# A change to a kernel

A Trainium2 kernel in raw Bass. Each change is traced through the code before it is run; then its result is given, and at the end why.

## The inputs

From the reference program:

~~~python
kernel_name = 'mk_seq_postln_d1_jaxref_r8_d5901f'
_drawn_inputs = setup_inputs
def setup_inputs(seed: int=0):
    np.random.seed(seed)
    _w = jnp.asarray
    def _L0_attn_setup():
        import jax, jax.numpy as jnp
        import numpy as np
        import math
        B, T, C = (2, 256, 256)
        NH, L = (16, 128)
        key = jax.random.key(seed)
        ks = jax.random.split(key, 7)
        s = 0.02
        return {'x': jax.random.normal(ks[0], (B, T, C), dtype=jnp.float32), 'W_lat': jax.random.normal(ks[1], (C, L), dtype=jnp.float32) * s, 'b_lat': jnp.zeros((L,), dtype=jnp.float32), 'W_d': jax.random.normal(ks[2], (C, NH * L), dtype=jnp.float32) * s, 'b_d': jnp.zeros((NH * L,), dtype=jnp.float32), 'W_proj': jax.random.normal(ks[3], (NH * L, C), dtype=jnp.float32) * s, 'b_proj': jnp.zeros((C,), dtype=jnp.float32)}
    _L0_attn_in = _L0_attn_setup()
    def _L0_ffn_setup():
        import jax, jax.numpy as jnp
        import numpy as np
        B, S, D, DFF = (4, 512, 256, 1024)
        CAPACITY_FACTOR = 0.5
        K = int(CAPACITY_FACTOR * S)
        key = jax.random.key(seed)
        ks = jax.random.split(key, 5)
        hidden_states = jax.random.normal(ks[0], (B, S, D), dtype=jnp.float32)
        router_weight = jax.random.normal(ks[1], (D,), dtype=jnp.float32) * 0.02
        router_bias = jnp.zeros((1,), dtype=jnp.float32)
        w1 = jax.random.normal(ks[2], (D, DFF), dtype=jnp.float32) * (1.0 / np.sqrt(D))
        b1 = jnp.zeros((DFF,), dtype=jnp.float32)
        w2 = jax.random.normal(ks[3], (DFF, D), dtype=jnp.float32) * (1.0 / np.sqrt(DFF))
        b2 = jnp.zeros((D,), dtype=jnp.float32)
        return {'hidden_states': hidden_states, 'router_weight': router_weight, 'router_bias': router_bias, 'w1': w1, 'b1': b1, 'w2': w2, 'b2': b2}
    _L0_ffn_in = _L0_ffn_setup()
    _d = {'L0_attn_x': _L0_attn_in['x'], 'L0_attn_W_lat': _L0_attn_in['W_lat'], 'L0_attn_b_lat': _L0_attn_in['b_lat'], 'L0_attn_W_d': _L0_attn_in['W_d'], 'L0_attn_b_d': _L0_attn_in['b_d'], 'L0_attn_W_proj': _L0_attn_in['W_proj'], 'L0_attn_b_proj': _L0_attn_in['b_proj'], 'L0_ffn_router_weight': _L0_ffn_in['router_weight'], 'L0_ffn_router_bias': _L0_ffn_in['router_bias'], 'L0_ffn_w1': _L0_ffn_in['w1'], 'L0_ffn_b1': _L0_ffn_in['b1'], 'L0_ffn_w2': _L0_ffn_in['w2'], 'L0_ffn_b2': _L0_ffn_in['b2']}
    _x0 = _d['L0_attn_x']
    _d['L0_attn_x'] = jax.random.normal(jax.random.fold_in(jax.random.key(seed), 1), (2, 512, 256), dtype=_x0.dtype)
    del _x0
    return _d
def setup_inputs(seed=0):
    import zlib
    import numpy as np
    out = dict(_drawn_inputs(seed))
    spreads = {'L0_attn_b_lat': (0.0, 0.1),
     'L0_attn_b_d': (0.0, 2.0),
     'L0_attn_b_proj': (0.0, 0.1),
     'L0_ffn_b1': (0.0, 0.596),
     'L0_ffn_b2': (0.0, 0.411)}
    factors = {'L0_attn_W_d': 6.639}
    for name, (base, spread) in spreads.items():
        noise = np.random.default_rng([zlib.crc32(name.encode()), seed]).standard_normal(out[name].shape)
        drawn = base * np.exp(spread * noise) if base else spread * noise
        out[name] = jnp.asarray(drawn.astype(out[name].dtype))
    for name, factor in factors.items():
        out[name] = (out[name] * factor).astype(out[name].dtype)
    return out
~~~

## The kernel

This version passes the check below. Parts that the changes do not touch are left out, as marked.

~~~python
import math
from contextlib import ExitStack
import concourse.bass as bass
from concourse import mybir
F32 = mybir.dt.float32
F32R = mybir.dt.float32r
BF16 = mybir.dt.bfloat16
ACT = mybir.ActivationFunctionType
ALU = mybir.AluOpType
AX_X = mybir.AxisListType.X
P = 128
BATCH, SEQ, DIM = 2, 512, 256
HEADS, LAT = 16, 128
FFN = 1024
KEEP = SEQ // 2
TILES = SEQ // P
CH = DIM // P
FCH = FFN // P
RCH = KEEP // P
UNITS = BATCH * HEADS
SCALE = 1.0 / math.sqrt(LAT)
EPS = 1e-5
MASKED = -1.0e38
# ... lines 24 to 31 stand in the diff
        def sb(name, shape, dt=F32, stack=top):
            return stack.enter_context(nc.sbuf_tensor(name, shape, dt))
        def sem(name):
            return top.enter_context(nc.semaphore(name))
        x1 = sb("x1", [P, BATCH * TILES, DIM])
        W2_AT = CH * FFN
        WF_COLS = W2_AT + FCH * DIM
# ... lines 39 to 44 left out
        earlier = sb("earlier", [P, P], BF16)
        iota_row = sb("iota_row", [P, KEEP])
        iota_col = sb("iota_col", [P, RCH])
        B_LAT, B_ONE, BIASES = HEADS, HEADS + 1, HEADS + 1 + FCH
        bias_rows = sb("bias_rows", [BIASES, P])
        bias_cols = sb("bias_cols", [P, BIASES])
# ... lines 51 to 57 left out
        sums = sb("sums", [P, 2, TILES])
        rinv = sb("rinv", [P, 2, TILES])
# ... lines 60 to 76 left out
        selT = sb("selT", [P, BATCH, RCH, SEQ], F32R)
        bank = [top.enter_context(nc.psum_tensor(f"bank{i}", [P, 512], F32)) for i in range(6)]
        ps_s3, ps_s2, ps_s10, ps_t0, ps_t1, ps_qy = bank
        ps_out = top.enter_context(nc.psum_tensor("ps_out", [P, TILES, DIM], F32))
        def sems(name):
            return [sem(f"{name}{b}") for b in range(BATCH)]
        x_in, wd_in, wp_in = sems("x_in"), sems("wd_in"), sems("wp_in")
        wlat_in, bias_in, rows_in, w1_in, w2_in = (sem(n) for n in ("wlat_in", "bias_in", "rows_in", "w1_in", "w2_in"))
        filled, ident_done, consts = sem("filled"), sem("ident_done"), sem("consts")
# ... lines 86 to 101 stand in the diff
            sems(n) for n in ("stats_done", "aggr_done", "var_done", "rstd_done", "ln_done"))
        dots_done, score_done, score_turned, score_row_done = (
            sems(n) for n in ("dots_done", "score_done", "score_turned", "score_row_done"))
# ... lines 105 to 110 left out
        hid_ready, gelu_done, hid_hi_done, hid_split = (
            sems(n) for n in ("hid_ready", "gelu_done", "hid_hi_done", "hid_split"))
        net_ready, net_hi_done, net_split = (
            sems(n) for n in ("net_ready", "net_hi_done", "net_split"))
        scattered, sum_done, stored = sems("scattered"), sems("sum_done"), sems("stored")
        def wait(eng, s, value):
            if not isinstance(value, int) or value > 0:
                eng.wait_ge(s, value)
        att = ExitStack()
        x_nat = sb("x_nat", [P, BATCH * TILES, DIM], F32, att)
        wlat_raw = sb("wlat_raw", [P, CH, LAT], F32, att)
        wlat_hi, wlat_lo = sb("wlat_hi", [P, CH, LAT], F32R, att), sb("wlat_lo", [P, CH, LAT], F32R, att)
        xT_hi = [sb(f"xT_hi{b}", [P, CH, SEQ], F32R, att) for b in range(BATCH)]
        xT_lo = [sb(f"xT_lo{b}", [P, CH, SEQ], F32R, att) for b in range(BATCH)]
# ... lines 125 to 142 stand in the diff
        xs_lo = sb("xs_lo", [P, BATCH, CH, KEEP], F32R)
        hid = sb("hid", [P, FCH, KEEP])
        gelu_first = sb("gelu_first", [P, 1])
        hid_hi = sb("hid_hi", [P, BATCH, FCH, KEEP], F32R)
        hid_lo = sb("hid_lo", [P, BATCH, FCH, KEEP], F32R)
        net_hi = sb("net_hi", [P, BATCH, RCH, DIM], F32R)
# ... lines 149 to 158 stand in the diff
            def live(self, k):
                return 0 <= self.fixed + k < UNITS
            def batch(self, k):
                return (self.fixed + k) // HEADS
            def place(self, k):
                return (self.fixed + k) % 2
            def use(self, k):
                return self.turn + (self.fixed + k) // 2
            def head(self, k):
# ... lines 168 to 170 left out
        def periods(eng, body):
            p = -1
            for first, times in LOOPS + [(LAST, 0)]:
                for q in range(p, first):
                    body(Period(q, q, 0))
                if times:
                    with eng.Fori(0, times) as i:
# ... lines 178 to 184 stand in the diff
        WF_PERIODS = [17, 18, 19, 20, 22, 23, 24, 25]
# ... lines 186 to 193 stand in the diff
            return (ps_s3, ps_s2)[c][:, 0:KEEP]
        ps_kT = ps_out[:, 0:2, :].rearrange("p a d -> p (a d)")
        ps_k = ps_out[:, 2:4, :].rearrange("p a d -> p (a d)")
        block = top.enter_context(nc.Block())
        @block.sync
        def _(sp):
            wd = W_d.rearrange("(c p) n -> p c n", p=P)
            def load_wd(unit, place, head, batch):
                wait(sp, wd_split, unit - 1)
                sp.dma_start(wd_raw[place][:], wd[:, :, bass.ds(head * LAT, LAT)]).then_inc(wd_in[place], 16)
            def load_wp(unit, place, head):
                wait(sp, wp_split, unit - 1)
                sp.dma_start(wp_raw[place][:], W_proj[bass.ds(head * LAT, LAT), :]).then_inc(wp_in[place], 16)
# ... lines 207 to 209 left out
            sp.dma_start(bias_rows[0:HEADS, :], b_d.rearrange("(h l) -> h l", l=LAT)).then_inc(bias_in, 16)
            sp.dma_start(bias_rows[B_LAT:B_LAT + 1, :], b_lat.rearrange("(a l) -> a l", a=1)).then_inc(bias_in, 16)
            sp.dma_start(bias_rows[B_ONE:B_ONE + FCH, :], b1.rearrange("(f l) -> f l", l=P)).then_inc(bias_in, 16)
# ... lines 213 to 216 left out
            for dst, src in ((bproj_all, b_proj), (b2_all, b2), (rw_all, router_w), (rb_all, router_b)):
                n = src.shape[0]
                sp.dma_start(dst[:], src.rearrange("(a n) -> a n", a=1).broadcast_to([P, n])).then_inc(rows_in, 16)
# ... lines 220 to 238 left out
        def _(pe):
            def product(dst, left, right, first=True, last=True, check=False):
                (lh, ll), (rh, rl) = left, right
                pe.matmul(dst, lh, rh, start=first, stop=False, skip_group_check=check)
                pe.matmul(dst, lh, rl, start=False, stop=False, skip_group_check=check)
                return pe.matmul(dst, ll, rh, start=False, stop=last, skip_group_check=check)
            def turn_x(b):
# ... lines 246 to 251 stand in the diff
                    last.then_inc(x_turned, 1)
            def project_k(b):
                pe.wait_ge(wlat_split, 1)
                if b:
                    pe.wait_ge(kT_done, b)
                for c in range(CH):
                    pe.wait_ge(x_split, CH * b + c + 1)
                    last = product(ps_kT, (wlat_hi[:, c, :], wlat_lo[:, c, :]),
                                   (xT_hi[b][:, c, :], xT_lo[b][:, c, :]), c == 0, c == CH - 1)
                last.then_inc(kT_ready, 1)
            def turn_k(b):
                pe.wait_ge(kT_done, b + 1)
                if b:
                    pe.wait_ge(k_split, b)
                for j in range(TILES):
                    last = pe.transpose(ps_k[:, j * P:(j + 1) * P], kT[b][:, j * P:(j + 1) * P], ident[:, :])
                last.then_inc(k_turned, 1)
            pe.wait_ge(ident_done, 1)
            turn_x(0)
            pe.wait_ge(bias_in, 48)
            pe.transpose(ps_s2[:, 0:BIASES], bias_rows[:, :], ident[0:BIASES, 0:BIASES]).then_inc(bias_turned, 1)
            project_k(0)
            pe.wait_ge(wd_split, 1)
            for c in range(CH):
                last = product(ps_qy[:, :], (wd_hi[0][:, c, :], wd_lo[0][:, c, :]),
# ... lines 277 to 304 stand in the diff
                wait(pe, pt_lo_done, p * 3 - (3, 4, 2)[n])
                if n == 1 and at.fixed - 1 in (AT_TURN, AT_RANK_ROW, AT_RANK):
                    pe.wait_ge({AT_TURN: score_row_done, AT_RANK_ROW: rank_row_done, AT_RANK: rank_done}[at.fixed - 1][0], 1)
                if at.fixed == 1 and n < CH:
                    pe.wait_ge(x_split, CH + n + 1)
                a = 0
                for i in tiles:
                    for j in range(i, TILES):
                        last = pe.transpose(dst[:, a:a + P], p_tile(s, j)[:, i * P:(i + 1) * P], ident[:, :])
                        a += P
                last.then_inc(pt_ready, 1)
            def queries(at):
                b, s = at.batch(1), at.place(1)
                wait(pe, wd_split, at.p + 2)
                wait(pe, y_lo_done, at.p - 1)
                for c in range(CH):
                    last = product(ps_qy[:, :], (wd_hi[s][:, c, :], wd_lo[s][:, c, :]),
                                   (xT_hi[b][:, c, :], xT_lo[b][:, c, :]), c == 0, c == CH - 1)
                last.then_inc(q_ready, 1)
            def project(at):
                b, s = at.batch(-2), at.place(-2)
                head = at.fixed - 2 - b * HEADS
                wait(pe, wp_split, at.p - 1)
                wait(pe, y_lo_done, at.p - 1)
                if head == 0:
                    if b:
                        pe.wait_ge(out_taken, 2 * b)
                    else:
                        pe.wait_ge(k_split, BATCH)
                        pe.wait_ge(kT_done, BATCH)
                for j in range(TILES):
                    t = slice(j * P, (j + 1) * P)
                    last = product(ps_out[:, j, :], (yT_hi[:, t], yT_lo[:, t]), (wp_hi[s][:, :], wp_lo[s][:, :]),
                                   head == 0 and j % 2 == 0, head == HEADS - 1, True)
                    if j == 1 and at.fixed == LAST - 1:
                        last.then_inc(proj_half, 1)
                last.then_inc(proj_done, 1)
            def values(at):
# ... lines 343 to 357 stand in the diff
                    last = pe.transpose(dst[:, j * P:(j + 1) * P], score[:, b, j:j + 1].to_broadcast([P, P]), ident[:, :])
                last.then_inc(score_turned[b], 1)
            def rank_cols(b, dst):
                pe.wait_ge(compared[b], 3 * TILES - 1)
                for j in range(TILES):
                    for i in range(TILES):
                        pe.matmul(dst[:, j:j + 1], beats[:, i, j * P:(j + 1) * P], ones_bf[:, 0:1],
                                  start=(i == 0), stop=False)
                    last = pe.matmul(dst[:, j:j + 1], ties[:, j, :], ones_bf[:, 0:1], start=False, stop=True)
                last.then_inc(rank_ready[b], 1)
            def rank_rows(b, dst):
                for j in range(TILES):
                    pe.matmul(dst[:, :], ones_bf[:, :], beats[:, j, :], start=(j == 0), stop=False)
                for j in range(TILES):
                    last = pe.matmul(dst[:, j * P:(j + 1) * P], ones_bf[:, :], ties[:, j, :], start=False,
                                     stop=(j == TILES - 1))
                last.then_inc(rank_row_ready[b], 1)
            def gather(b):
                pe.wait_ge(x1_split[b], 2)
# ... lines 377 to 383 stand in the diff
                        t, cs = b * TILES + j, slice(c * P, (c + 1) * P)
                        pe.matmul(chosen_bank(c), x1_hi[:, t, cs], sel[:, t, :], start=(j == 0), stop=False,
                                  skip_group_check=True)
                        last = pe.matmul(chosen_bank(c), x1_lo[:, t, cs], sel[:, t, :], start=False,
                                         stop=(j == TILES - 1), skip_group_check=True)
                        if j == TILES - 1:
                            last.then_inc(gathered[b], 1)
            def hidden(b, fs):
                for f in fs:
                    if f == 0:
                        pe.wait_ge(xs_split[b], CH)
# ... lines 395 to 410 stand in the diff
                for r in range(RCH):
# ... lines 412 to 426 stand in the diff
                    pe.wait_ge(rank_done[1], 1)
                    pe.wait_ge(rank_row_done[1], 1)
                else:
                    pe.wait_ge(sum_done[0], TILES)
                for q in range(RCH):
                    pe.wait_ge(net_split[b], q + 1)
                    for j in range(TILES):
                        dst = (ps_t0, ps_t1)[j // 2][:, (j % 2) * DIM:(j % 2 + 1) * DIM]
                        one = selT[:, b, q, j * P:(j + 1) * P]
                        pe.matmul(dst, one, net_hi[:, b, q, :], start=(q == 0 and j % 2 == 0), stop=False,
                                  skip_group_check=True)
                        last = pe.matmul(dst, one, net_lo[:, b, q, :], start=False, stop=(q == RCH - 1),
                                         skip_group_check=True)
# ... lines 440 to 447 stand in the diff
                if at.live(0):
                    scores(at, (3, 2))
                if at.live(1) and at.fixed >= 0:
                    queries(at)
                if at.live(0):
# ... lines 453 to 455 left out
                if at.live(-1):
                    turn(at, 2)
                if at.live(-2):
                    if at.fixed == LAST - 1:
                        hidden(0, range(0, 2))
                    project(at)
# ... lines 462 to 469 stand in the diff
                if at.fixed == AT_TURN:
                    turn_scores(0, ps_t1)
                if at.fixed == AT_RANK:
                    rank_cols(0, ps_t1)
# ... lines 474 to 486 stand in the diff
            hidden(1, range(FCH))
            for r in range(RCH):
                net_out(1, r)
            scatter(1)
        @block.scalar
        def _(act):
# ... lines 493 to 499 stand in the diff
                    act.wait_ge(x_turned, CH * b + c + 1)
                    act.copy(xT_hi[b][:, c, :], (ps_t0, ps_t1)[c][:, :]).then_inc(x_hi_done, 1)
            def kT_high(b):
                act.wait_ge(kT_done, b + 1)
# ... lines 504 to 515 stand in the diff
                    wait(act, negmax_done, at.p * 4 + (4 - j if j > 1 else 4))
                    act.activation(p_tile(s, j), score_bank[j], ACT.Exp, bias=negmax[:, s, j:j + 1],
# ... lines 518 to 525 stand in the diff
                    wait(act, y_ready, p - 1)
                    wait(act, proj_done, p - 2)
                    act.copy(yT_hi[:, :], ps_qy[:, :]).then_inc(y_hi_done, 1)
                if at.fixed - 1 == AT_TURN:
                    row_of_scores(0, ps_t1)
                if at.fixed - 1 == AT_RANK:
# ... lines 532 to 539 stand in the diff
                    turned(at, 1)
                if at.live(0):
                    wait(act, pt_ready, p * 3 - 3)
# ... lines 543 to 558 stand in the diff
                if at.fixed == UNITS - 1:
                    act.wait_ge(consts, CONSTS)
# ... lines 561 to 563 left out
            def x1_high(b):
                for half in range(2):
                    t = slice(b * TILES + 2 * half, b * TILES + 2 * half + 2)
                    act.wait_ge(ln_done[b], 2 * half + 2)
                    act.copy(x1_hi[:, t, :], x1[:, t, :]).then_inc(x1_hi_done[b], 1)
            def row_of_scores(b, src):
                act.wait_ge(score_turned[b], 1)
                if b:
                    act.wait_ge(compared[0], 3 * TILES - 1)
                act.copy(score_row[:, :], src[:, :]).then_inc(score_row_done[b], 1)
                act.activation(half_tanh[:, b, :], score[:, b, :], ACT.Tanh, bias=0.0, scale=0.5).then_inc(tanh_done[b], 1)
            def row_of_ranks(b, src):
# ... lines 576 to 578 left out
                act.copy(rank_row[:, :], src[:, :]).then_inc(rank_row_done[b], 1)
            def col_of_ranks(b, src):
                act.wait_ge(rank_ready[b], 1)
                if b:
# ... lines 583 to 596 stand in the diff
                    act.copy(xs_hi[:, b, c, :], chosen_bank(c)).then_inc(xs_hi_done[b], 1)
            def net_high(b, r):
# ... lines 599 to 628 stand in the diff
                                  ALU.add).then_inc(kT_done, 1)
            def kT_low(b):
                dve.wait_ge(kT_hi_done, b + 1)
# ... lines 632 to 642 stand in the diff
            kT_bias(0)
# ... lines 644 to 649 stand in the diff
                                  bproj_all[:, :].unsqueeze(1).broadcast_to([P, TILES, DIM]),
                                  ALU.add).then_inc(x1_started, 1)
            def maxima(at, js):
                s = at.place(0)
                for j in js:
                    if j:
                        wait(dve, scores_ready, at.p * 3 + {3: 1, 2: 2, 1: 3}[j])
                    dve.tensor_reduce(negmax[:, s, j:j + 1], score_bank[j], AX_X, ALU.max,
# ... lines 658 to 666 stand in the diff
                    wait(dve, y_hi_done, p - 1)
                    dve.tensor_tensor(yT_lo[:, :], ps_qy[:, :], yT_hi[:, :].bitcast(F32),
                                      ALU.subtract).then_inc(y_lo_done, 1)
                if at.live(0):
                    maxima(at, (3, 2))
# ... lines 672 to 698 stand in the diff
                if at.fixed == HEADS + 1:
                    for half in range(2):
# ... lines 701 to 722 left out
            def take_out(b, half):
                dve.wait_ge(*((proj_half, 1) if b and half == 0 else (proj_done, (b + 1) * HEADS)))
                dve.wait_ge(x1_started, b + 1)
                t = slice(b * TILES + 2 * half, b * TILES + 2 * half + 2)
                dve.tensor_tensor(x1[:, t, :], ps_out[:, 2 * half:2 * half + 2, :], x1[:, t, :],
                                  ALU.add).then_inc(out_taken, 1)
            def layernorm_stats(b, which, half):
                k = which * BATCH + b
                tiles = range(2 * half, 2 * half + 2)
# ... lines 732 to 838 left out
        def _(pool):
            def split(hi, lo, src, hi_done, split_done, number):
                pool.tensor_tensor(hi, src, zero[:, 0:src.free_size()].rearrange("p (a c) -> p a c", a=src.shape[1]) if len(src.shape) == 3 else
                                   zero[:, 0:src.free_size()], ALU.add).then_inc(hi_done, 1)
                wait(pool, hi_done, number + 1)
                pool.tensor_tensor(lo, src, hi.bitcast(F32), ALU.subtract).then_inc(split_done, 1)
            def split_wd(unit, place, use):
                wait(pool, wd_in[place], (use + 1) * 16)
                wait(pool, q_ready, unit - 1)
# ... lines 848 to 858 left out
            pool.wait_ge(filled, 4)
            pool.affine_select(out=mask_bf[:, :], in_=mask_bf[:, :], compare_op=ALU.is_ge, fill=MASKED, base=0,
# ... lines 861 to 868 stand in the diff
                if at.live(2):
                    split_wd(at.p + 2, at.place(2), at.use(2))
                if at.live(-1):
                    s = at.place(-1)
                    wait(pool, wp_in[s], (at.use(-1) + 1) * 16)
                    wait(pool, proj_done, at.p - 2)
                    split(wp_hi[s][:], wp_lo[s][:], wp_raw[s][:], wp_hi_done, wp_split, at.p - 1)
                if at.fixed == 1:
                    pool.memset(ones_bf[:, :], 1.0).then_inc(consts, 1)
                    pool.iota(iota_row[:, :], pattern=[[1, KEEP]], base=0, channel_multiplier=0,
                              allow_small_or_imprecise_dtypes=True).then_inc(consts, 1)
                    pool.iota(iota_col[:, :], pattern=[[P, RCH]], base=0, channel_multiplier=1,
                              allow_small_or_imprecise_dtypes=True).then_inc(consts, 1)
                    pool.memset(minus_half[:, :], -0.5).then_inc(consts, 1)
                    pool.memset(ones_row[:, :], 1.0).then_inc(consts, 1)
# ... lines 884 to 945 left out
~~~

## The check

Each version is built for the chip and then run in the instruction-level simulator with its race detector on. The run must end, and the outputs must be finite and agree with the reference within bounds. A version can fail by a data race, a semaphore race, a deadlock, NaN or inf, wrong values, a read of memory that it has not written, or a refusal by the build. The simulator fills memory that was never written with NaN and refuses most reads of bytes that still belong to an earlier tile.

## Change 1, to the kernel above

~~~diff
--- before.py
+++ after.py
@@ -24,8 +24,8 @@
 MIN_N = 256
 P_OFF = [P * (j * (j + 1) // 2) for j in range(TILES)]
 P_COLS = P * TILES * (TILES + 1) // 2
-PT_OFF = {3: P, 2: 2 * P, 1: 4 * P, 0: 7 * P}
-PT_COLS = 11 * P
+PT_OFF = {2: 0, 1: 2 * P, 0: 5 * P}
+PT_COLS = 9 * P
 def mk_layer_kernel(nc, x, W_lat, b_lat, W_d, b_d, W_proj, b_proj, router_w, router_b,
                     w1, b1, w2, b2, out):
     with ExitStack() as top:
@@ -86,16 +86,20 @@
         bias_turned, bias_done = sem("bias_turned"), sem("bias_done")
         wlat_hi_done, wlat_split = sem("wlat_hi_done"), sem("wlat_split")
         x_turned, x_hi_done, x_split, x1_started = sem("x_turned"), sem("x_hi_done"), sem("x_split"), sem("x1_started")
-        kT_ready, kT_done, kT_hi_done, kT_split = sem("kT_ready"), sem("kT_done"), sem("kT_hi_done"), sem("kT_split")
-        k_turned, k_hi_done, k_split = sem("k_turned"), sem("k_hi_done"), sem("k_split")
+        kT_ready, kT_done, kT_hi_done, kT_first_done, kT_split = (
+            sem(n) for n in ("kT_ready", "kT_done", "kT_hi_done", "kT_first_done", "kT_split"))
+        k_turned, k_last_done, k_hi_done, k_split = (
+            sem(n) for n in ("k_turned", "k_last_done", "k_hi_done", "k_split"))
         wd_hi_done, wd_split = sem("wd_hi_done"), sem("wd_split")
         wp_hi_done, wp_split = sem("wp_hi_done"), sem("wp_split")
         wf_hi_done, wf_split = sem("wf_hi_done"), sem("wf_split")
-        q_ready, q_hi_done, q_lo_done = sem("q_ready"), sem("q_hi_done"), sem("q_lo_done")
+        q_ready, q_first_done, q_hi_done, q_lo_done = (
+            sem(n) for n in ("q_ready", "q_first_done", "q_hi_done", "q_lo_done"))
         scores_ready, negmax_done, exp_done, rinv_done = (
             sem(n) for n in ("scores_ready", "negmax_done", "exp_done", "rinv_done"))
         norm_act, norm_dve = sem("norm_act"), sem("norm_dve")
-        pt_ready, pt_hi_done, pt_lo_done = sem("pt_ready"), sem("pt_hi_done"), sem("pt_lo_done")
+        pt_ready, pt_last_done, pt_hi_done, pt_lo_done = (
+            sem(n) for n in ("pt_ready", "pt_last_done", "pt_hi_done", "pt_lo_done"))
         y_ready, y_hi_done, y_lo_done = sem("y_ready"), sem("y_hi_done"), sem("y_lo_done")
         proj_done, proj_half, out_taken = sem("proj_done"), sem("proj_half"), sem("out_taken")
         stats_done, aggr_done, var_done, rstd_done, ln_done = (
@@ -125,18 +129,22 @@
         kT = [sb(f"kT{b}", [P, SEQ], F32, att) for b in range(BATCH)]
         kT_hi = [sb(f"kT_hi{b}", [P, SEQ], F32R, att) for b in range(BATCH)]
         kT_lo = [sb(f"kT_lo{b}", [P, SEQ], F32R, att) for b in range(BATCH)]
-        k_hi = [sb(f"k_hi{b}", [P, TILES, LAT], F32R, att) for b in range(BATCH)]
-        k_lo = [sb(f"k_lo{b}", [P, TILES, LAT], F32R, att) for b in range(BATCH)]
+        kT_first = [sb(f"kT_first{b}", [P, P], F32, att) for b in range(BATCH)]
+        k_hi = [sb(f"k_hi{b}", [P, TILES - 1, LAT], F32R, att) for b in range(BATCH)]
+        k_lo = [sb(f"k_lo{b}", [P, TILES - 1, LAT], F32R, att) for b in range(BATCH)]
+        k_last = [sb(f"k_last{b}", [P, LAT], F32, att) for b in range(BATCH)]
         wd_raw = [sb(f"wd_raw{s}", [P, CH, LAT], F32, att) for s in range(2)]
         wd_hi = [sb(f"wd_hi{s}", [P, CH, LAT], F32R, att) for s in range(2)]
         wd_lo = [sb(f"wd_lo{s}", [P, CH, LAT], F32R, att) for s in range(2)]
         wp_raw = [sb(f"wp_raw{s}", [P, DIM], F32, att) for s in range(2)]
         wp_hi = [sb(f"wp_hi{s}", [P, DIM], F32R, att) for s in range(2)]
         wp_lo = [sb(f"wp_lo{s}", [P, DIM], F32R, att) for s in range(2)]
+        qT_first = [sb(f"qT_first{s}", [P, P], F32, att) for s in range(2)]
         qT_hi = [sb(f"qT_hi{s}", [P, SEQ], F32R, att) for s in range(2)]
         qT_lo = [sb(f"qT_lo{s}", [P, SEQ], F32R, att) for s in range(2)]
         yT_hi, yT_lo = sb("yT_hi", [P, SEQ], F32R, att), sb("yT_lo", [P, SEQ], F32R, att)
         probs = [sb(f"probs{s}", [P, P_COLS], F32, att) for s in range(2)]
+        pT_last = sb("pT_last", [P, P], F32, att)
         pT_hi, pT_lo = sb("pT_hi", [P, PT_COLS], F32R, att), sb("pT_lo", [P, PT_COLS], F32R, att)
         att.close()
         xs_hi = sb("xs_hi", [P, BATCH, CH, KEEP], F32R)
@@ -149,10 +157,10 @@
         net_lo = sb("net_lo", [P, BATCH, RCH, DIM], F32R)
         def p_tile(s, j):
             return probs[s][:, P_OFF[j]:P_OFF[j] + (j + 1) * P]
-        score_bank = {3: ps_s3[:, :], 2: ps_s2[:, 0:384], 1: ps_s10[:, MIN_N:2 * MIN_N], 0: ps_s10[:, 0:P]}
-        turns = [([0], ps_t0, slice(PT_OFF[0], PT_OFF[0] + 4 * P)),
-                 ([1], ps_t1, slice(PT_OFF[1], PT_OFF[1] + 3 * P)),
-                 ([3, 2], ps_t0, slice(PT_OFF[3], PT_OFF[3] + 3 * P))]
+        score_bank = {3: ps_s3[:, :], 2: ps_s2[:, 0:3 * P], 1: ps_s10[:, 2 * P:4 * P], 0: ps_s10[:, 0:P]}
+        turns = [([0], ps_t0, ps_t0[:, :], slice(PT_OFF[0], PT_OFF[0] + 4 * P)),
+                 ([1], ps_t1, ps_t1[:, 0:3 * P], slice(PT_OFF[1], PT_OFF[1] + 3 * P)),
+                 ([3, 2], ps_t0, ps_t0[:, P:3 * P], slice(PT_OFF[2], PT_OFF[2] + 2 * P))]
         class Period:
             def __init__(self, p, fixed, turn):
                 self.p, self.fixed, self.turn = p, fixed, turn
@@ -178,7 +186,7 @@
                         for q in range(first, first + 2):
                             body(Period(i * 2 + q, q, i))
                 p = first + 2 * times
-        CONSTS = 10
+        CONSTS = 8
         (AT_STATS, AT_APPLY, AT_SCORE, AT_TURN, AT_COMPARE, AT_COMPARE_2, AT_RANK, AT_RANK_ROW,
          AT_SELECT_T) = range(HEADS + 2, HEADS + 11)
         AT_SELECT = AT_RANK_ROW
@@ -186,8 +194,9 @@
         WF_PART = WF_COLS // len(WF_PERIODS)
         def x1_of(b):
             return x1[:, b * TILES:(b + 1) * TILES, :]
+        hidden_banks = [ps_s10, ps_s3, ps_s2, ps_qy]
         def hidden_bank(f):
-            return (ps_s10, ps_s2, ps_qy, ps_s10)[f // 2][:, (f % 2) * KEEP:(f % 2 + 1) * KEEP]
+            return hidden_banks[f % len(hidden_banks)][:, 0:KEEP]
         def net_bank(b, r):
             return ps_out[:, 2 * r + b, :]
         def chosen_bank(c):
@@ -246,6 +255,8 @@
                 pe.wait_ge(x_in[b], 32 if b == 0 else 16)
                 for c in range(CH):
                     dst = (ps_t0, ps_t1)[c]
+                    if b:
+                        pe.wait_ge(x_split, c + 1)
                     for j in range(TILES):
                         last = pe.transpose(dst[:, j * P:(j + 1) * P],
                                             x_nat[:, b * TILES + j, c * P:(c + 1) * P], ident[:, :])
@@ -277,28 +288,33 @@
                                (xT_hi[0][:, c, :], xT_lo[0][:, c, :]), c == 0, c == CH - 1)
             last.then_inc(q_ready, 1)
             turn_k(0)
-            pe.wait_ge(consts, 4)
-            pe.wait_ge(kT_split, 1)
+            turn_x(1)
+            pe.wait_ge(consts, 2)
             pe.wait_ge(bias_done, 1)
             def scores(at, js):
                 p, b, s = at.p, at.batch(0), at.place(0)
-                if at.fixed == HEADS and js[0] == TILES - 1:
-                    pe.wait_ge(kT_split, 2)
+                if at.fixed == b * HEADS:
+                    pe.wait_ge(kT_split, b + 1)
+                    pe.wait_ge(kT_first_done, b + 1)
                 for j in js:
-                    n = max((j + 1) * P, MIN_N)
-                    dst = {3: ps_s3[:, :], 2: ps_s2[:, 0:384], 1: ps_s10[:, MIN_N:], 0: ps_s10[:, 0:MIN_N]}[j]
+                    n = (j + 1) * P
+                    dst = score_bank[j]
                     if j == 3:
                         wait(pe, q_lo_done, p + 1)
+                        wait(pe, q_first_done, p + 1)
                     if j:
                         wait(pe, exp_done, p * 4 - {3: 3, 2: 2, 1: 0}[j])
                     t = slice(j * P, (j + 1) * P)
-                    product(dst, (qT_hi[s][:, t], qT_lo[s][:, t]), (kT_hi[b][:, 0:n], kT_lo[b][:, 0:n]), last=False)
+                    if j:
+                        product(dst, (qT_hi[s][:, t], qT_lo[s][:, t]), (kT_hi[b][:, 0:n], kT_lo[b][:, 0:n]), last=False)
+                    else:
+                        pe.matmul(dst, qT_first[s][:, :], kT_first[b][:, :], start=True, stop=False)
                     last = pe.matmul(dst[:, t], ident_bf[:, :], mask_bf[:, :], start=False, stop=True)
                     if j != 1:
                         last.then_inc(scores_ready, 1)
             def turn(at, n):
                 p, s = at.p, at.place(-1)
-                tiles, dst, _ = turns[n]
+                tiles, dst, _, _ = turns[n]
                 if n == 0:
                     wait(pe, norm_act, p)
                     wait(pe, norm_dve, p * 3)
@@ -343,15 +359,16 @@
                 p, b = at.p, at.batch(-1)
                 if at.fixed - 1 == b * HEADS:
                     pe.wait_ge(k_split, b + 1)
+                    pe.wait_ge(k_last_done, b + 1)
                 wait(pe, q_lo_done, p + 2 if at.live(1) else UNITS)
-                for i, ready in ((0, 1), (1, 2), (2, 3), (3, 3)):
-                    if i < 3:
-                        wait(pe, pt_lo_done, p * 3 - 3 + ready)
-                    n = max((TILES - i) * P, MIN_N)
-                    a = PT_OFF[i] + (TILES - i) * P - n
-                    last = product(ps_qy[:, SEQ - n:], (k_hi[b][:, i, :], k_lo[b][:, i, :]),
-                                   (pT_hi[:, a:a + n], pT_lo[:, a:a + n]), i == 0, i == TILES - 1)
-                last.then_inc(y_ready, 1)
+                for i in range(TILES - 1):
+                    wait(pe, pt_lo_done, p * 3 - 2 + i)
+                    n = (TILES - i) * P
+                    t = slice(PT_OFF[i], PT_OFF[i] + n)
+                    product(ps_qy[:, SEQ - n:], (k_hi[b][:, i, :], k_lo[b][:, i, :]),
+                            (pT_hi[:, t], pT_lo[:, t]), i == 0, False)
+                wait(pe, pt_last_done, p)
+                pe.matmul(ps_qy[:, SEQ - P:], k_last[b][:, :], pT_last[:, :], start=False, stop=True).then_inc(y_ready, 1)
             def turn_scores(b, dst):
                 pe.wait_ge(score_done[b], 1)
                 for j in range(TILES):
@@ -377,7 +394,7 @@
                 pe.wait_ge(exp_done, 4 * UNITS)
                 if b:
                     pe.wait_ge(xs_split[0], CH)
-                    pe.wait_ge(gelu_done[0], 4)
+                    pe.wait_ge(gelu_done[0], FCH)
                 for j in range(TILES):
                     pe.wait_ge(sel_done[b], j + 1)
                     for c in range(CH):
@@ -395,16 +412,15 @@
                         pe.wait_ge(wf_split, len(WF_PERIODS))
                         if b:
                             pe.wait_ge(gelu_done[0], FCH)
-                    if f == 4 and b == 0:
+                    if f == 3 and b == 0:
                         pe.wait_ge(y_lo_done, UNITS)
-                    if f == 6:
-                        pe.wait_ge(gelu_done[b], 2)
+                    if f >= len(hidden_banks):
+                        pe.wait_ge(gelu_done[b], f - len(hidden_banks) + 1)
                     for c in range(CH):
                         w = slice(c * FFN + f * P, c * FFN + (f + 1) * P)
                         last = product(hidden_bank(f), (wf_hi[:, w], wf_lo[:, w]),
                                        (xs_hi[:, b, c, :], xs_lo[:, b, c, :]), c == 0, c == CH - 1)
-                    if f % 2:
-                        last.then_inc(hid_ready[b], 1)
+                    last.then_inc(hid_ready[b], 1)
             def start_net():
                 pe.wait_ge(out_taken, 2 * BATCH)
                 pe.wait_ge(consts, CONSTS)
@@ -412,15 +428,16 @@
                     for b in range(BATCH):
                         pe.matmul(net_bank(b, r), ones_row[:, :], b2_all[0:1, :], start=(b == 0), stop=False,
                                   skip_group_check=True)
-            def net_out(b, r):
-                for f in range(FCH):
+            def net_out(b, r, fs=range(FCH)):
+                for f in fs:
                     if r == 0:
                         pe.wait_ge(hid_split[b], f + 1)
                     w = slice(W2_AT + f * DIM, W2_AT + (f + 1) * DIM)
                     t = slice(r * P, (r + 1) * P)
                     last = product(net_bank(b, r), (hid_hi[:, b, f, t], hid_lo[:, b, f, t]),
                                    (wf_hi[:, w], wf_lo[:, w]), False, f == FCH - 1, True)
-                last.then_inc(net_ready[b], 1)
+                    if f == FCH - 1:
+                        last.then_inc(net_ready[b], 1)
             def scatter(b):
                 pe.wait_ge(selT_done[b], RCH)
                 if b == 0:
@@ -440,8 +457,6 @@
                         if j % 2 and q == RCH - 1:
                             last.then_inc(scattered[b], 1)
             def period(at):
-                if at.fixed == 1:
-                    project_k(1)
                 if at.live(-1):
                     turn(at, 0)
                     turn(at, 1)
@@ -462,8 +477,7 @@
                 if at.live(-1):
                     values(at)
                 if at.fixed == 0:
-                    turn_x(1)
-                if at.fixed == 1:
+                    project_k(1)
                     turn_k(1)
                 if at.fixed in (AT_TURN, AT_RANK_ROW, AT_RANK):
                     pe.wait_ge(pt_lo_done, at.p * 3 - 1)
@@ -474,13 +488,16 @@
                 if at.fixed == AT_RANK_ROW:
                     rank_rows(0, ps_t1)
             periods(pe, period)
-            hidden(0, range(2, FCH))
+            hidden(0, range(2, 6))
             start_net()
-            net_out(0, 0)
+            hidden(0, range(6, FCH))
+            net_out(0, 0, range(0, 2))
             turn_scores(1, ps_t0)
-            net_out(0, 1)
+            net_out(0, 0, range(2, FCH))
+            net_out(0, 1, range(0, 6))
             pe.wait_ge(score_row_done[1], 1)
             rank_cols(1, ps_t0)
+            net_out(0, 1, range(6, FCH))
             rank_rows(1, ps_t1)
             gather(1)
             scatter(0)
@@ -493,7 +510,10 @@
             def split_queries(k, place, head):
                 wait(act, q_ready, k + 1)
                 wait(act, scores_ready, k * 3 - 3)
-                act.activation(qT_hi[place][:, :], ps_qy[:, :], ACT.Identity, bias=bias_cols[:, bass.ds(head, 1)],
+                bias = bias_cols[:, bass.ds(head, 1)]
+                act.activation(qT_first[place][:, :], ps_qy[:, 0:P], ACT.Identity, bias=bias,
+                               scale=1.0).then_inc(q_first_done, 1)
+                act.activation(qT_hi[place][:, P:], ps_qy[:, P:], ACT.Identity, bias=bias,
                                scale=1.0).then_inc(q_hi_done, 1)
             def x_high(b):
                 for c in range(CH):
@@ -504,12 +524,14 @@
                 act.mul(kT_hi[b][:, :], kT[b][:, :], SCALE).then_inc(kT_hi_done, 1)
             def k_high(b):
                 act.wait_ge(k_turned, b + 1)
-                act.copy(k_hi[b][:, :, :], ps_k.rearrange("p (j l) -> p j l", l=LAT)).then_inc(k_hi_done, 1)
+                act.copy(k_last[b][:, :], ps_k[:, SEQ - P:]).then_inc(k_last_done, 1)
+                act.copy(k_hi[b][:, :, :], ps_k[:, 0:SEQ - P].rearrange("p (j l) -> p j l", l=LAT)).then_inc(k_hi_done, 1)
             x_high(0)
             kT_high(0)
             act.wait_ge(bias_done, 1)
             split_queries(0, 0, 0)
             k_high(0)
+            x_high(1)
             def exps(at, js):
                 s = at.place(0)
                 for j in js:
@@ -518,8 +540,9 @@
                                    scale=1.0, accum_out=sums[:, s, j:j + 1]).then_inc(exp_done, 1)
             def turned(at, n):
                 wait(act, pt_ready, at.p * 3 - 2 + n)
-                dst = turns[n][2]
-                act.copy(pT_hi[:, dst], turns[n][1][:, 0:dst.stop - dst.start]).then_inc(pt_hi_done, 1)
+                if n == 2:
+                    act.copy(pT_last[:, :], ps_t0[:, 0:P]).then_inc(pt_last_done, 1)
+                act.copy(pT_hi[:, turns[n][3]], turns[n][2]).then_inc(pt_hi_done, 1)
             def period(at):
                 p = at.p
                 if at.live(-2):
@@ -532,8 +555,6 @@
                     col_of_ranks(0, ps_t1)
                 if at.fixed - 1 == AT_RANK_ROW:
                     row_of_ranks(0, ps_t1)
-                if at.fixed == 1:
-                    kT_high(1)
                 if at.live(-1):
                     wait(act, y_ready, p - 1)
                     turned(at, 0)
@@ -543,16 +564,16 @@
                     exps(at, (3, 2))
                 if at.live(1) and at.fixed >= 0:
                     split_queries(p + 1, at.place(1), at.head(1))
+                if at.live(0):
+                    wait(act, rinv_done, p * 2 + 1)
+                    act.mul(p_tile(at.place(0), 3), p_tile(at.place(0), 3),
+                            rinv[:, at.place(0), 3:4]).then_inc(norm_act, 1)
                 if at.live(-1):
                     turned(at, 2)
                 if at.live(0):
                     exps(at, (1, 0))
-                    wait(act, rinv_done, p + 1)
-                    act.mul(p_tile(at.place(0), 3), p_tile(at.place(0), 3),
-                            rinv[:, at.place(0), 3:4]).then_inc(norm_act, 1)
                 if at.fixed == 0:
-                    x_high(1)
-                if at.fixed == 1:
+                    kT_high(1)
                     k_high(1)
                 if at.fixed == AT_SCORE:
                     x1_high(0)
@@ -583,14 +604,20 @@
                     act.wait_ge(sel_done[0], TILES)
                 act.copy(rank[:, :], src[:, 0:TILES]).then_inc(rank_done[b], 1)
             def gelu(b, f):
-                if f % 2 == 0:
-                    act.wait_ge(hid_ready[b], f // 2 + 1)
+                act.wait_ge(hid_ready[b], f + 1)
                 if b:
                     act.wait_ge(hid_split[0], f + 1)
                 act.activation(hid[:, f, :], hidden_bank(f), ACT.Gelu_apprx_tanh,
                                bias=bias_cols[:, B_ONE + f:B_ONE + f + 1], scale=1.0).then_inc(gelu_done[b], 1)
+            def hidden_high(b, f):
                 act.wait_ge(gelu_done[b], f + 1)
                 act.copy(hid_hi[:, b, f, :], hid[:, f, :]).then_inc(hid_hi_done[b], 1)
+            def hidden_layer(b):
+                gelu(b, 0)
+                for f in range(1, FCH):
+                    gelu(b, f)
+                    hidden_high(b, f - 1)
+                hidden_high(b, FCH - 1)
             def chosen(b):
                 for c in range(CH):
                     act.wait_ge(gathered[b], c + 1)
@@ -599,30 +626,27 @@
                 act.wait_ge(net_ready[b], r + 1)
                 act.copy(net_hi[:, b, r, :], net_bank(b, r)).then_inc(net_hi_done[b], 1)
             periods(act, period)
-            for f in range(FCH):
-                gelu(0, f)
+            hidden_layer(0)
+            row_of_scores(1, ps_t0)
             x1_high(1)
-            row_of_scores(1, ps_t0)
             net_high(0, 0)
             col_of_ranks(1, ps_t0)
             row_of_ranks(1, ps_t1)
             net_high(0, 1)
             chosen(1)
-            for f in range(FCH):
-                gelu(1, f)
+            hidden_layer(1)
             for r in range(RCH):
                 net_high(1, r)
         @block.vector
         def _(dve):
             def queries_low(k, place, head):
                 wait(dve, q_hi_done, k + 1)
-                dve.scalar_tensor_tensor(qT_lo[place][:, :], ps_qy[:, :], bias_cols[:, bass.ds(head, 1)],
-                                         qT_hi[place][:, :].bitcast(F32), ALU.add, ALU.subtract).then_inc(q_lo_done, 1)
-            def x_low(b):
-                for c in range(CH):
-                    dve.wait_ge(x_hi_done, CH * b + c + 1)
-                    dve.tensor_tensor(xT_lo[b][:, c, :], (ps_t0, ps_t1)[c][:, :],
-                                      xT_hi[b][:, c, :].bitcast(F32), ALU.subtract).then_inc(x_split, 1)
+                dve.scalar_tensor_tensor(qT_lo[place][:, P:], ps_qy[:, P:], bias_cols[:, bass.ds(head, 1)],
+                                         qT_hi[place][:, P:].bitcast(F32), ALU.add, ALU.subtract).then_inc(q_lo_done, 1)
+            def x_low(b, c):
+                dve.wait_ge(x_hi_done, CH * b + c + 1)
+                dve.tensor_tensor(xT_lo[b][:, c, :], (ps_t0, ps_t1)[c][:, :],
+                                  xT_hi[b][:, c, :].bitcast(F32), ALU.subtract).then_inc(x_split, 1)
             def kT_bias(b):
                 dve.wait_ge(kT_ready, b + 1)
                 dve.tensor_scalar(kT[b][:, :], ps_kT, bias_cols[:, B_LAT:B_LAT + 1], None,
@@ -632,11 +656,13 @@
                 dve.wait_ge(kT_done, b + 1)
                 dve.scalar_tensor_tensor(kT_lo[b][:, :], kT[b][:, :], SCALE, kT_hi[b][:, :].bitcast(F32),
                                          ALU.mult, ALU.subtract).then_inc(kT_split, 1)
+                dve.tensor_scalar(kT_first[b][:, :], kT[b][:, 0:P], SCALE, None, ALU.mult).then_inc(kT_first_done, 1)
             def k_low(b):
                 dve.wait_ge(k_hi_done, b + 1)
-                dve.tensor_tensor(k_lo[b][:, :, :], ps_k.rearrange("p (j l) -> p j l", l=LAT),
+                dve.tensor_tensor(k_lo[b][:, :, :], ps_k[:, 0:SEQ - P].rearrange("p (j l) -> p j l", l=LAT),
                                   k_hi[b][:, :, :].bitcast(F32), ALU.subtract).then_inc(k_split, 1)
-            x_low(0)
+            for c in range(CH):
+                x_low(0, c)
             dve.wait_ge(bias_turned, 1)
             dve.tensor_copy(bias_cols[:, :], ps_s2[:, 0:BIASES]).then_inc(bias_done, 1)
             dve.wait_ge(bias_done, 1)
@@ -644,6 +670,7 @@
             kT_low(0)
             queries_low(0, 0, 0)
             k_low(0)
+            x_low(1, 0)
             def start_x1(b):
                 dve.wait_ge(rows_in, 64)
                 dve.tensor_tensor(x1_of(b), x_nat[:, b * TILES:(b + 1) * TILES, :],
@@ -658,9 +685,18 @@
                                       negate=True).then_inc(negmax_done, 1)
             def turned(at, n):
                 wait(dve, pt_hi_done, at.p * 3 - 2 + n)
-                dst = turns[n][2]
-                dve.tensor_tensor(pT_lo[:, dst], turns[n][1][:, 0:dst.stop - dst.start],
-                                  pT_hi[:, dst].bitcast(F32), ALU.subtract).then_inc(pt_lo_done, 1)
+                _, _, src, dst = turns[n]
+                dve.tensor_tensor(pT_lo[:, dst], src, pT_hi[:, dst].bitcast(F32), ALU.subtract).then_inc(pt_lo_done, 1)
+            def inverse_sums(at, js, exps):
+                s = at.place(0)
+                wait(dve, exp_done, at.p * 4 + exps)
+                dve.reciprocal(rinv[:, s, js], sums[:, s, js]).then_inc(rinv_done, 1)
+            def normalise(at, js):
+                s = at.place(0)
+                wait(dve, rinv_done, at.p * 2 + (1 if js[0] > 1 else 2))
+                for j in js:
+                    dve.tensor_scalar(p_tile(s, j), p_tile(s, j), rinv[:, s, j:j + 1], None,
+                                      ALU.mult).then_inc(norm_dve, 1)
             def period(at):
                 p = at.p
                 if at.live(-2):
@@ -672,27 +708,25 @@
                 if at.live(-1):
                     turned(at, 0)
                     turned(at, 1)
+                if at.fixed == 0:
+                    x_low(1, 1)
+                if at.live(0):
+                    inverse_sums(at, slice(2, 4), 2)
+                    normalise(at, (2,))
                 if at.live(1) and at.fixed >= 0:
                     queries_low(p + 1, at.place(1), at.head(1))
-                if at.fixed == 1:
-                    kT_low(1)
                 if at.live(0):
                     maxima(at, (1, 0))
+                if at.fixed == 0:
+                    kT_bias(1)
                 if at.live(-1):
                     turned(at, 2)
                 if at.live(0):
-                    s = at.place(0)
-                    wait(dve, exp_done, p * 4 + 4)
-                    dve.reciprocal(rinv[:, s, :], sums[:, s, :]).then_inc(rinv_done, 1)
-                    wait(dve, rinv_done, p + 1)
-                    for j in (2, 1, 0):
-                        dve.tensor_scalar(p_tile(s, j), p_tile(s, j), rinv[:, s, j:j + 1], None,
-                                          ALU.mult).then_inc(norm_dve, 1)
+                    inverse_sums(at, slice(0, 2), 4)
+                    normalise(at, (1, 0))
                 if at.fixed == 0:
-                    x_low(1)
+                    kT_low(1)
                     start_x1(0)
-                    kT_bias(1)
-                if at.fixed == 1:
                     k_low(1)
                 if at.fixed == 2:
                     start_x1(1)
@@ -861,8 +895,6 @@
                                pattern=[[-1, P]], channel_multiplier=1).then_inc(consts, 1)
             pool.wait_ge(ident_done, 1)
             pool.tensor_copy(ident_bf[:, :], ident[:, :]).then_inc(consts, 1)
-            pool.memset(pT_hi[:, 0:P].bitcast(F32), 0.0).then_inc(consts, 1)
-            pool.memset(pT_lo[:, 0:P].bitcast(F32), 0.0).then_inc(consts, 1)
             pool.affine_select(out=earlier[:, :], in_=earlier[:, :], compare_op=ALU.is_gt, fill=0.0,
                                base=0, pattern=[[1, P]], channel_multiplier=-1).then_inc(consts, 1)
             def period(at):
~~~

### Trace

**1. Inventory, in diff order.**
- `PT_OFF`/`PT_COLS`: the zero padding goes; 9 blocks remain.
- New semaphores: `kT_first_done`, `k_last_done`, `q_first_done`, `pt_last_done`.
- New fp32 buffers: `kT_first`, `k_last`, `qT_first`, `pT_last`; `k_hi`/`k_lo` hold 3 tiles.
- `score_bank` and `turns`: sources become explicit views. `CONSTS` 10 to 8.
- `hidden_banks`: one bank per `f`, cycling s10, s3, s2, qy.
- `turn_x(1)` moves to the preamble; `project_k(1)`/`turn_k(1)` move to the end of period 0.
- `scores`, `values`: plain fp32 for the narrow block. `gather`, `hidden`, `net_out` and the tail are changed.
- ACT: split copies, `mul` before `turned(at, 2)`, `hidden_layer`, `row_of_scores(1)` before `x1_high(1)`.
- DVE: `x_low(b, c)`, two-part `inverse_sums`/`normalise`, batch 1 work in period 0.
- Pool: two memsets removed.

**2. Do the transposed probabilities line up?** Turn 2 visits i=3 (j=3), which fills ps_t0 columns 0:128, then i=2 (j=2,3), which fills 128:384. ACT copies `ps_t0[:, 0:P]` to `pT_last` and 128:384 to slice 0:256. `values` reads i=2 at 0:256, i=1 at 256:640 and i=0 at 640:1152, and 1152 = 9*128. Output starts are 0, 128 and 256, then `ps_qy[:, SEQ - P:]` for i=3 with `start=False`. Only i=0 has start set and it covers all 512 columns, so every has-written bit is set. The arithmetic agrees.

**3. Waits in `values`.** Turns increment three times per period from p=1. For i=0,1,2 the waits are 3p-2, 3p-1 and 3p; at p=1 that is 1, 2, 3, and at p=32 94, 95, 96. `pt_last_done` reaches p in period p. ACT overwrites `pT_last` only after `wait(act, y_ready, p - 1)`, and `y_ready` sits on the matmul that reads it.

**4. Scores.** j=1 writes ps_s10 256:512, then j=0 starts a group in 0:128. Its start clears the bank's bits while j=1 is already finished, so no partial sum is lost. j=0 reads `qT_first` and `kT_first`, both whole [P, P], and the mask matmul adds to 0:128. Columns 0:128 of `qT_hi`/`qT_lo` are no longer written; j=1..3 use columns from 128 on, so nothing reads them. `at.fixed == b * HEADS` waits for `kT_split` and `kT_first_done` at 1 (unit 0) and 2 (unit 16).

**5. Can `qT_first` be overwritten early?** For k=p+1 ACT waits `scores_ready >= 3p`, which includes j=0 of unit p-1, the last reader of that place. Closed. The bank ps_qy is another matter: `values` waits only for `q_lo_done`, not `q_first_done`. `q_lo_done` follows `q_hi_done`, whose activation is queued behind the `qT_first` activation. The Trainium skill (PSUM, engine versus sequencer instructions) calls the ScalarE queue strict FIFO, and the increment is attached to an engine instruction. The same chain covers `k_last` through `k_split` and the `pT_last` read through `pt_lo_done`.

**6. Preamble and period 0.** `turn_x(1)` writes ps_t0 after `x_split >= 1` and ps_t1 after `x_split >= 2`, so batch 0 readers have finished. ACT `x_high(1)` follows `k_high(0)`; DVE does `x_low(1, 0)`, then `x_low(1, 1)` after `maxima(at, (3, 2))`. PE `project_k(1)` needs `x_split` 3 and 4 and `kT_done` 1, after PE has issued its period 0 scores and queries. DVE `kT_bias(1)` comes after `queries_low` and `maxima(at, (1, 0))`, which need only that earlier PE work. `turn_k(1)` needs `kT_done` 2 and `k_split` 1. ACT then runs `kT_high(1)` and `k_high(1)`; DVE `kT_low(1)` and `k_low(1)` follow. No cycle. Period 1 turns still wait `x_split` 3 and 4.

**7. Normalisation.** ACT issues exp 3 and 2, giving `exp_done` 4p+2; DVE inverts sums 2:4, giving `rinv_done` 2p+1. ACT waits 2p+1 for tile 3 and DVE does tile 2. The second half waits `exp_done` 4p+4, gives 2p+2, and `normalise(at, (1, 0))` waits 2p+2. At p=0 the values are 1 and 2, at p=31 63 and 64. DVE still adds three `norm_dve` and ACT one `norm_act`. Does ACT's earlier wait lock up? The producing DVE instruction needs only the two exps ahead of the `mul` on ACT. `turned(at, 2)` on DVE follows `maxima(at, (1, 0))`, so `exps(at, (1, 0))` is not held either.

**8. Constants.** The increments are mask, identity copy, `earlier`, then five at period 1: 8 in all. PE's 2 covers mask and identity.

**9. Hidden banks.** f=0 uses ps_s10 and f=1 ps_s3; `gather` waited for `exp_done` at 128 and f=0 waits `xs_split[b] >= CH`, so the chosen rows in ps_s3 and ps_s2 are drained. f=3 waits `y_lo_done` 32 for ps_qy. f=4..7 wait `gelu_done` 1..4, the former user of each bank. `hid_ready` now adds 8 and `gelu` waits f+1. `gather(1)` waits all 8 before reusing ps_s3 and ps_s2. `hidden_high(b, f - 1)` still waits its own gelu, and `gelu(1, f)` keeps `hid_split[0]`.

**10. Tail.** `net_out` in pieces adds `net_ready` once, at f=7. The r=1 pieces come after r=0 has waited for all `hid_split`. ACT reads r=0's bank of `ps_out` while PE writes r=1's other bank. `row_of_scores(1)` now precedes `x1_high(1)`, and `start_net` precedes hidden 6 and 7. Could `score_done[1]`, `hid_split[0]` or `out_taken` depend on what now comes later? The DVE and Pool tails are left out, so their order cannot be checked; printed lines show no such dependence.

**11. Reused SBUF.** Buffers after `att.close()` reuse attention space. Added per partition: 1024 (`kT_first`), 1024 (`k_last`), 1024 (`qT_first`), 512 (`pT_last`). Removed: 2048 (`k_hi`, `k_lo`) and 2048 (`pT`). The net is -512. `kT_first` plus the smaller key buffers and `k_last` total the old 8192, so later offsets up to wp are unchanged. The last reads of `k_last` and `kT_first` precede PE's hidden(0) at the end, which gates every hidden write.

**12. Weighing.** No printed line gives a fault. The riskiest new access is ACT's `qT_first` read of ps_qy, closed by ACT queue order into `q_hi_done` and then `wait(pe, q_lo_done, p + 2 ...)`. The residual risk is a deadlock in the unseen tail of DVE or Pool. The forecast is that the version passes.

Verdict before the run: it passes the check (chance of passing: 82 in 100).

### Result

The version passed the check.

## Why change 1 passed

A near version failed with a data race:

~~~text
PsumBankConflict: PSUM bank conflict (core 0): Activation READ(bank2) and the earlier PE WRITE(bank2) both use PSUM bank 2, partitions 0-31, and nothing orders them: the earlier instruction is PE instruction #1749 and engine Activation is only synchronized with PE instructions through #1743.
Prior Instruction I-2090 :  PE Matmult out=[dt.float32@bank2_set+256:[[512, 128], [1, 256]]] in=[dt.float32r@xs_hi_set+256:[[1024, 128], [1, 256]], dt.float32r@wf_lo_set+1152:[[4096, 128], [1, 128]]] start_tensor_calc=False stop_tensor_calc=True tile_size=(128, 128) tile_position=(0, 0)  update:S[hid_ready0]++1
[cut]
~~~

From that version to this one:

~~~diff
--- before.py
+++ after.py
@@ -195,6 +195,7 @@
         def x1_of(b):
             return x1[:, b * TILES:(b + 1) * TILES, :]
+        hidden_banks = [ps_s10, ps_s3, ps_s2, ps_qy]
         def hidden_bank(f):
-            return (ps_s10, ps_s2, ps_qy, ps_s10)[f // 2][:, (f % 2) * KEEP:(f % 2 + 1) * KEEP]
+            return hidden_banks[f % len(hidden_banks)][:, 0:KEEP]
         def net_bank(b, r):
             return ps_out[:, 2 * r + b, :]
@@ -394,5 +395,5 @@
                 if b:
                     pe.wait_ge(xs_split[0], CH)
-                    pe.wait_ge(gelu_done[0], 4)
+                    pe.wait_ge(gelu_done[0], FCH)
                 for j in range(TILES):
                     pe.wait_ge(sel_done[b], j + 1)
@@ -412,8 +413,8 @@
                         if b:
                             pe.wait_ge(gelu_done[0], FCH)
-                    if f == 4 and b == 0:
+                    if f == 3 and b == 0:
                         pe.wait_ge(y_lo_done, UNITS)
-                    if f == 6:
-                        pe.wait_ge(gelu_done[b], 2)
+                    if f >= len(hidden_banks):
+                        pe.wait_ge(gelu_done[b], f - len(hidden_banks) + 1)
                     for c in range(CH):
                         w = slice(c * FFN + f * P, c * FFN + (f + 1) * P)
~~~

The easiest place to break is the hidden layer. PE now runs `last.then_inc(hid_ready[b], 1)` after every `f`, and ACT's `gelu` waits for `hid_ready[b]` at f + 1. ACT may therefore read chunk f while PE writes chunk f + 1.

The near version put f = 0 and f = 1 in the two halves of `ps_s10`. Its message prints a PE write at bank 2, offset 256, with weights at 1152 = 1024 + 128, so c = 1, f = 1. ACT was synchronized only through #1743, six matmuls before #1749: exactly the end of f = 0. The reader is likely `gelu(0, 0)`; the message does not print it. The columns are disjoint, but the message's rule, and the Trainium skill's PSUM page, count conflicts by bank and partition quadrant.

Here `hidden_banks[f % len(hidden_banks)][:, 0:KEEP]` puts neighbouring chunks in different banks. Reuse is held by `pe.wait_ge(gelu_done[b], f - len(hidden_banks) + 1)`: f = 4 waits for 1, f = 7 for 4. The first use of `ps_qy`, now at f = 3, waits for `y_lo_done`. `gather(1)` waits for `gelu_done[0]` at `FCH`, because f = 5 and f = 6 now use `ps_s3` and `ps_s2`.

The trace in hindsight. The forecast was right. Step 9 decided it: it set out the four banks, the waits 1..4 for f = 4..7, and the full wait in `gather(1)`. It did not say why per-chunk signalling forbids two neighbouring chunks in one bank when PE does not wait for the first one's reader, and step 12 named the `qT_first` read of `ps_qy` as riskiest instead. Step 10 left the DVE and Pool tails open because those lines are left out; the pass settles that doubt for deadlock in the simulator only. A chip run of either version is not run.

To carry over. When a change signals a consumer after each chunk instead of each pair, check that the next chunk goes to another PSUM bank, and that every reuse of a bank waits for its last reader.
